# A change to a kernel

A Trainium2 kernel in Tile for eight cores. Each change is traced through the code before it is run; then its result is given, and at the end why.

## The inputs

From the reference program:

~~~python
kernel_name = 'mk_perceiver_d1_seqx_r4_191c13'
~~~

The reference program's inputs, by name, type and shape, before any split over the cores:

~~~text
x: bfloat16 [128, 32, 1024]
ctx_1024: bfloat16 [128, 257, 256]
mask_SxS2_ff0: bfloat16 [32, 257]
L0_attn_Lambda_ri: bfloat16 [64, 2]
L0_attn_p_ri: bfloat16 [64, 2]
L0_attn_q_ri: bfloat16 [64, 2]
L0_attn_Vc_ri: bfloat16 [64, 64, 2]
L0_attn_Ct_ri: bfloat16 [1, 64, 2]
L0_attn_Bp: bfloat16 [64, 1]
L0_attn_D: bfloat16 [1]
L0_attn_log_step: bfloat16 [1]
L0_ffn_A_w: bfloat16 [512, 1024]
L0_ffn_B_w: bfloat16 [1024, 512]
L0_ffn_Wq_w: bfloat16 [16, 1024]
L0_ffn_keys: bfloat16 [64, 16]
~~~

## The kernel

This version passes the check below.

~~~python
import numpy as np
import ml_dtypes
import concourse.bass as bass
import concourse.tile as tile
from concourse import mybir
from concourse.kernels.custom_comms.operand import DstId, get_peer_info, remote_transfer
from concourse.libnrt import PhysicalAddress
A = mybir.AluOpType
F = mybir.ActivationFunctionType
AX = mybir.AxisListType
f32 = mybir.dt.float32
bf16 = mybir.dt.bfloat16
PSUM = bass.MemoryType.PSUM
NB = 16
NT = 4
EPS = 1e-5
def input_shard_spec():
    c = ("core_a", "core_b", "hbm")
    return {"x": (c, None, None), "ctx_1024": (c, None, None)}
def _consts():
    p = np.arange(128)
    ident = np.eye(128)
    onehot = (np.arange(256)[None, :] % 32 == p[:, None] % 32).astype(float)
    col = np.arange(32)
    indk = np.zeros((128, 4, 2, 32))
    for bi in range(4):
        for h in range(2):
            indk[:, bi, h, :] = col[None, :] == (bi * 8 + h * 4 + p[:, None] // 32)
    cb = np.concatenate([ident, onehot, indk.reshape(128, 256), np.kron(np.eye(4), np.eye(32)[::-1])], axis=1)
    k = np.arange(1024)
    phi = np.pi * k / 1024
    cos2 = np.cos(phi).reshape(2, 512)
    sin2 = np.sin(phi).reshape(2, 512)
    cosn = np.repeat(cos2, 64, axis=0)
    sinn = np.repeat(sin2, 64, axis=0)
    kk = 128 * np.arange(8)[None, :] + p[:, None]
    cosc = np.cos(np.pi * kk / 1024)
    ph = 2 * np.pi * kk[:, None, :] * (np.arange(8)[None, :, None] + 0.5) / 1024
    er, ei = np.cos(ph), np.sin(ph)
    e = np.zeros((128, 2, 8, 2, 8))
    e[:, 0, :, 0, :] = er
    e[:, 0, :, 1, :] = -ei
    e[:, 1, :, 0, :] = ei
    e[:, 1, :, 1, :] = er
    ang = 2 * np.pi * np.outer(p, p) / 128
    dc = np.cos(ang) / 1024
    ds = -np.sin(ang) / 1024
    tri = (p[:, None] < p[None, :]).astype(float)
    cf = np.concatenate([cosn, sinn, cosc, e.reshape(128, 256), dc, ds, tri], axis=1)
    return cb.astype(ml_dtypes.bfloat16), cf.astype(np.float32)
def kernel(tc, ins, outs):
    nc = tc.nc
    V, S, T, G = nc.vector, nc.scalar, nc.tensor, nc.gpsimd
    x, ctx, mask = ins["x"], ins["ctx_1024"], ins["mask_SxS2_ff0"]
    out = outs[0]
    cb_np, cf_np = _consts()
    cb_d = nc.inline_tensor(cb_np, name="const_b")
    cf_d = nc.inline_tensor(cf_np, name="const_f")
    from contextlib import ExitStack
    with ExitStack() as es:
        sb1 = es.enter_context(tc.tile_pool(name="sb1", bufs=1))
        sb2 = es.enter_context(tc.tile_pool(name="sb2", bufs=2))
        sb3 = es.enter_context(tc.tile_pool(name="sb3", bufs=3))
        psc = es.enter_context(tc.tile_pool(name="psc", bufs=2, space=PSUM))
        pmm = es.enter_context(tc.tile_pool(name="pmm", bufs=1, space=PSUM))
        pff = es.enter_context(tc.tile_pool(name="pff", bufs=1, space=PSUM))
        p1 = es.enter_context(tc.tile_pool(name="p1", bufs=1, space=PSUM))
        dr = es.enter_context(tc.tile_pool(name="dr", bufs=1, space=bass.MemoryType.DRAM))
        every = sb1.tile([128, 7, NT, 1024], bf16, name="every")
        xf = x[:, :, :].flatten_outer_dims()
        xt = [sb1.tile([128, 1024], bf16, name=f"x{t}") for t in range(NT)]
        cn = []
        def load_ctx(t, parts, extra=None):
            c = sb1.tile([128, 4, 2, 256], bf16, name=f"ctx{t}", tag="cx", bufs=3)
            cn.append(c)
            n = 4 // parts
            for i in range(parts):
                nc.sync.dma_start(
                    out=c[:, i * n:(i + 1) * n].rearrange("p b c f -> p b (c f)"),
                    in_=ctx[t * 4 + i * n:t * 4 + (i + 1) * n, 0:256, :].rearrange("b (p c) f -> p b (c f)", c=2))
                if extra is not None and i == 0:
                    nc.sync.dma_start(out=extra[:], in_=mask[:, :].unsqueeze(0).broadcast_to([4, 32, 257]))
        prm_b = sb1.tile([64, 6], bf16, name="prm_b")
        lam_b = sb1.tile([64, 2], bf16, name="lam_b")
        vc_b = sb1.tile([64, 64, 2], bf16, name="vc_b")
        bp_b = sb1.tile([64, 64], bf16, name="bp_b")
        ls_b = sb1.tile([64, 1], bf16, name="ls_b")
        d_b = sb1.tile([1, 1], bf16, name="d_b")
        cb = sb1.tile([128, 768], bf16, name="cb")
        cf = sb1.tile([128, 1672], f32, name="cf")
        warm = sb1.tile([1, 1], f32, name="warm")
        V.memset(warm[:], 0.0)
        v256 = sb1.tile([32, NT, 33], bf16, name="v256")
        V.memset(v256[:], 1.0)
        ctl = sb1.tile([NB, 256], bf16, name="ctl")
        nc.scalar.dma_start(out=xt[0][:, 512:1024], in_=xf[0:128, 512:1024])
        S.activation(warm[:], warm[:], F.Exp)
        nhalf = sb1.tile([128, 1], f32, name="nhalf")
        V.memset(nhalf[:], -0.5)
        mrep = sb1.tile([128, 257], bf16, name="mrep")
        nc.sync.dma_start(out=xt[0][:, 0:512], in_=xf[0:128, 0:512])
        nc.sync.dma_start(out=cb[:], in_=cb_d[:, :])
        load_ctx(0, 4, mrep)
        nc.scalar.dma_start(out=vc_b[:], in_=ins["L0_attn_Vc_ri"][:, :, :])
        nc.scalar.dma_start(out=bp_b[:], in_=ins["L0_attn_Bp"][:, :].rearrange("n o -> o n").broadcast_to([64, 64]))
        nc.scalar.dma_start(out=prm_b[:, 0:2], in_=ins["L0_attn_Ct_ri"][0, :, :])
        nc.scalar.dma_start(out=cf[:, 0:1024], in_=cf_d[:, 0:1024])
        nc.gpsimd.dma_start(out=prm_b[:, 2:4], in_=ins["L0_attn_q_ri"][:, :])
        nc.gpsimd.dma_start(out=prm_b[:, 4:6], in_=ins["L0_attn_p_ri"][:, :])
        nc.gpsimd.dma_start(out=lam_b[:], in_=ins["L0_attn_Lambda_ri"][:, :])
        nc.gpsimd.dma_start(out=ls_b[:], in_=ins["L0_attn_log_step"][:].unsqueeze(0).broadcast_to([64, 1]))
        nc.gpsimd.dma_start(out=ctl[:], in_=ctx[:, 256, :])
        def load_v256(eng, t):
            eng.dma_start(
                out=v256[:, t, 0:32],
                in_=ctx[t * 4:t * 4 + 4, 256, :].rearrange("b (g d) -> b g d", d=32))
        load_v256(nc.gpsimd, 0)
        ident = cb[:, 0:128]
        onehot = cb[:, 128:384]
        flip = cb[:, 640:768]
        indk = cb[:, 384:640].rearrange("p (b h c) -> p b h c", b=4, h=2)
        a_n = sb1.tile([128, 4, 1024], bf16, name="a_n")
        b_n = sb1.tile([128, 8, 512], bf16, name="b_n")
        wq = sb1.tile([16, 1024], bf16, name="wq")
        ky = sb1.tile([64, 16], bf16, name="ky")
        nc.sync.dma_start(out=xt[1][:], in_=xf[128:256, :])
        load_ctx(1, 1)
        nc.sync.dma_start(out=cf[:, 1024:1672], in_=cf_d[:, 1024:1672])
        nc.sync.dma_start(out=d_b[:], in_=ins["L0_attn_D"][:].unsqueeze(0))
        for t in range(1, NT):
            load_v256(nc.sync, t)
        nc.sync.dma_start(out=a_n[:], in_=ins["L0_ffn_A_w"][:, :].rearrange("(j p) m -> p j m", p=128))
        nc.sync.dma_start(out=wq[:], in_=ins["L0_ffn_Wq_w"][:, :])
        nc.sync.dma_start(out=ky[:], in_=ins["L0_ffn_keys"][:, :])
        nc.sync.dma_start(out=b_n[:], in_=ins["L0_ffn_B_w"][:, :].rearrange("(j p) m -> p j m", p=128))
        for t in range(2, NT):
            nc.sync.dma_start(out=xt[t][:], in_=xf[t * 128:(t + 1) * 128, :])
            load_ctx(t, 1)
        v33 = [sb1.tile([128, 4, 2, 8, 33], bf16, name=f"v33_{t}") for t in range(2)]
        for t in range(2):
            V.memset(v33[t][:, :, :, :, 32:33], 1.0)
        ones = sb1.tile([128, 1], bf16, name="ones")
        V.memset(ones[:], 1.0)
        mz = sb1.tile([128, 32], bf16, name="mz")
        V.memset(mz[:], 0.0)
        mrows = [sb1.tile([128, 128], bf16, name=f"mrow{i}") for i in range(2)]
        for m in mrows:
            V.memset(m[:], 0.0)
        crow = sb1.tile([128, 1024], bf16, name="crow")
        V.memset(crow[:], 0.0)
        k256 = sb1.tile([128, 2, NB], bf16, name="k256")
        def tail_keys():
            V.tensor_copy(mz[0:32, :], mrep[0:32, 256:257].broadcast_to([32, 32]))
            ptl = p1.tile([128, 2, NB], bf16, name="ptl", tag="tr")
            for h in range(2):
                T.transpose(ptl[:, h], ctl[:, h * 128:(h + 1) * 128], ident[0:NB, 0:NB])
            V.tensor_copy(k256[:], ptl[:])
        kd = sb1.tile([128, NT, 4, 2, 32], bf16, name="kd")
        vd = sb1.tile([32, 2, 4, 8, 33], bf16, name="vd")
        def tails_k(t):
            for h in range(2):
                (V if t == 0 else G).tensor_tensor(
                    kd[:, t, :, h, :], indk[:, :, h, :],
                    k256[:, h, t * 4:t * 4 + 4].unsqueeze(2).broadcast_to([128, 4, 32]), A.mult)
        def tails_v(t):
            G.tensor_tensor(
                vd[:, t % 2].rearrange("p b g e -> p (b g) e"),
                ident[0:32, 0:32].unsqueeze(2).broadcast_to([32, 32, 33]),
                v256[:, t, :].unsqueeze(1).broadcast_to([32, 32, 33]), A.mult)
        def rstd_of(mv, name, scale=1.0):
            ve = sb3.tile([128, 2], f32, name=name, tag="rstd")
            if scale == 1.0:
                V.tensor_scalar(ve[:, 0:1], mv[:, 1:2], EPS, None, A.add)
            else:
                V.tensor_scalar(ve[:, 0:1], mv[:, 1:2], EPS, scale, A.add, A.mult)
            G.tensor_tensor(ve[:, 1:2], ve[:, 0:1], nhalf[:], A.pow)
            return ve[:, 1:2]
        def stats(src, name):
            st = sb3.tile([128, 2, 6], f32, name=name + "s", tag="bst")
            for i in range(2):
                V.bn_stats(st[:, i], src[:, i * 512:(i + 1) * 512])
            mv = sb3.tile([128, 2], f32, name=name + "m", tag="bmv")
            V.bn_aggr(mv[:], st[:])
            return mv
        rcs = sb1.tile([128, 16, 8], f32, name="rcs")
        xp, qT, et, kT, ex, an, x1T = {}, {}, {}, {}, {}, {}, {}
        qs = {}
        def q_stats(t):
            mv = stats(xt[t], f"q{t}")
            rs = rstd_of(mv, f"qr{t}", 32.0)
            xp[t] = sb2.tile([128, 2, 4, 4, 32], bf16, name="xp", bufs=3)
            for h in range(2):
                (V if t == 0 else G).tensor_copy(xp[t][:, h], xt[t][:, h * 512:(h + 1) * 512].rearrange("p (g r d) -> p r g d", g=4, r=4))
            qs[t] = (mv, rs)
        def q_norm(t):
            mv, rs = qs[t]
            qn = sb2.tile([128, 1024], bf16, name="qn", bufs=1)
            V.tensor_scalar(qn[:], xp[t][:].rearrange("p h r g d -> p (h r g d)"), mv[:, 0:1], rs, A.subtract, A.mult)
            qs[t] = qn
        def q_trans(t):
            pq = p1.tile([128, 2, 4, 128], bf16, name="pq", tag="tr")
            qv = qs[t][:].rearrange("p (h r k) -> p h r k", h=2, r=4)
            for h in range(2):
                for r in range(4):
                    T.transpose(pq[:, h, r], qv[:, h, r], ident)
            qT[t] = sb2.tile([128, 2, 4, 128], bf16, name="qT")
            V.tensor_copy(qT[t][:, 0], pq[:, 0])
            S.copy(qT[t][:, 1], pq[:, 1])
        def q_tail(t, safe=False):
            pe = p1.tile([32, 128], f32, name="pe", tag="tr")
            T.matmul(pe[:], lhsT=mz[:], rhs=onehot[:, 0:128], start=True, stop=False)
            for bi in range(4):
                for h in range(2):
                    T.matmul(pe[:].rearrange("p (r s) -> p r s", r=4), lhsT=kd[:, t, bi, h, :],
                             rhs=qT[t][:, h, :, bi * 32:bi * 32 + 32], start=False, stop=(bi == 3 and h == 1 and not safe))
            if safe:
                for bi in range(4):
                    T.matmul(pe[:], lhsT=place[:, 24 - 8 * bi:56 - 8 * bi], rhs=nmT[4 * t + bi][0:8, :], start=False,
                             stop=(bi == 3))
            et[t] = sb2.tile([32, 128], bf16, name="et")
            S.activation(et[t][:], pe[:], F.Exp)
        def keys(i):
            t, bi = divmod(i, 4)
            pk = p1.tile([128, 2, 256], bf16, name="pk", tag="tr")
            for h in range(2):
                for c in range(2):
                    T.transpose(pk[:, h, c * 128:(c + 1) * 128], cn[t][:, bi, c, h * 128:(h + 1) * 128], ident)
            kT[i] = sb2.tile([128, 2, 256], bf16, name="kT", bufs=3)
            (S.copy if i in (2, 4) else V.tensor_copy)(kT[i][:], pk[:])
        def vals(i):
            t, bi = divmod(i, 4)
            G.tensor_copy(v33[t % 2][:, bi, :, :, 0:32], cn[t][:, bi].rearrange("p c (g d) -> p c g d", d=32))
        pss = {}
        def scores(i, safe=False):
            t, bi = divmod(i, 4)
            ps = [psc.tile([128, 2, 2, 2, 128], f32, name="ps") for _ in range(2)]
            for c in range(2):
                for g in range(4):
                    lo = 32 * g
                    T.matmul(ps[g // 2][:, g % 2, :, c, :], lhsT=mrep[lo:lo + 32, c:256:2],
                             rhs=onehot[lo:lo + 32, :].rearrange("p (h k) -> p h k", h=2),
                             start=(c == 0), stop=False, skip_group_check=True)
            for c in range(2):
                for h in range(2):
                    for g in range(4):
                        lo = 32 * g
                        T.matmul(ps[g // 2][:, g % 2, h, c, :].rearrange("p (r s) -> p r s", r=4),
                                 lhsT=kT[i][lo:lo + 32, h, c * 128:(c + 1) * 128],
                                 rhs=qT[t][lo:lo + 32, h, :, bi * 32:bi * 32 + 32],
                                 start=False, stop=(c == 1 and h == 1 and not safe), skip_group_check=True)
            if safe:
                for c in range(2):
                    for h in range(2):
                        for g in range(4):
                            T.matmul(ps[g // 2][:, g % 2, h, c, :], lhsT=select[:, 4 * h + g, :], rhs=nmT[i][:],
                                     start=False, stop=(c == 1 and h == 1), skip_group_check=True)
            pss[i] = ps
        def expo(i, gp):
            e = sb3.tile([128, 2, 2, 2, 128], bf16, name="e", bufs=4)
            S.activation(e[:], pss[i][gp][:], F.Exp)
            ex[i, gp] = e
        nmT = {}
        place = select = None
        def max_setup():
            nonlocal place, select
            place = sb1.tile([8, 56], bf16, name="place")
            V.memset(place[:], 0.0)
            V.tensor_copy(place[:, 24:32], ident[0:8, 0:8])
            select = sb1.tile([128, 8, 128], bf16, name="select", tag="s4a")
            V.tensor_copy(select[:], ident[:, 0:8].unsqueeze(2).broadcast_to([128, 8, 128]))
        def maxes(i):
            t, bi = divmod(i, 4)
            qb = sb1.tile([128, 2, 4, 32], bf16, name="qb", tag="s4b")
            V.tensor_copy(qb[:], qT[t][:, :, :, bi * 32:bi * 32 + 32])
            m8 = sb1.tile([128, 8], f32, name="m8", tag="s4c")
            for h in range(2):
                for g in range(4):
                    lo = 32 * g
                    pm = p1.tile([128, 257], f32, name="pmax", tag="pv")
                    for c in range(2):
                        T.matmul(pm[:, c * 128:(c + 1) * 128], lhsT=onehot[lo:lo + 32, 0:128],
                                 rhs=mrep[lo:lo + 32, c:256:2], start=(c == 0), stop=False, skip_group_check=True)
                    T.matmul(pm[:, 256:257], lhsT=onehot[lo:lo + 32, 0:128], rhs=mrep[lo:lo + 32, 256:257],
                             start=False, stop=False, skip_group_check=True)
                    lq = qb[lo:lo + 32, h].rearrange("p r s -> p (r s)")
                    T.matmul(pm[:, 0:256], lhsT=lq, rhs=kT[i][lo:lo + 32, h, :], start=False, stop=False,
                             skip_group_check=True)
                    T.matmul(pm[:, 256:257], lhsT=lq, rhs=k256[lo:lo + 32, h, i:i + 1], start=False, stop=True,
                             skip_group_check=True)
                    V.tensor_reduce(m8[:, 4 * h + g:4 * h + g + 1], pm[:], AX.X, A.max)
            mb = sb1.tile([128, 8], bf16, name="m8b", tag="s4d")
            V.tensor_scalar(mb[:], m8[:], -1.0, None, A.mult)
            pt = p1.tile([8, 128], bf16, name="pmt", tag="tr")
            T.transpose(pt[:], mb[:], ident)
            nmT[i] = sb1.tile([128, 128], bf16, name=f"nmT{bi}", tag=f"nmT{bi}")
            V.memset(nmT[i][:], 0.0)
            V.tensor_copy(nmT[i][0:8, :], pt[:])
        pvs = {}
        def values(i, gp):
            t, bi = divmod(i, 4)
            if gp == 0:
                pv = pvs[i] = p1.tile([128, 8, 33], f32, name="pv", tag="pv")
                T.matmul(pv[:], lhsT=et[t][:], rhs=vd[:, t % 2, bi], start=True, stop=False, skip_group_check=True)
            pv = pvs[i]
            for g2 in range(2):
                for h in range(2):
                    g = h * 4 + gp * 2 + g2
                    for c in range(2):
                        T.matmul(pv[:, g, :], lhsT=ex[i, gp][:, g2, h, c, :], rhs=v33[t % 2][:, bi, c, g, :],
                                 start=False, stop=(gp == 1 and g2 == 1 and h == 1 and c == 1),
                                 skip_group_check=True)
            if gp == 0:
                return
            rc = rcs[:, i]
            V.reciprocal(rc, pv[:, :, 32])
            an[i] = sb1.tile([128, 8, 32], bf16, name=f"an{bi}", tag=f"an{bi}", bufs=2)
            V.tensor_tensor(an[i][:], pv[:, :, 0:32], rc.unsqueeze(2).broadcast_to([128, 8, 32]), A.mult)
        toep = sb1.tile([128, 1024], bf16, name="toep")
        def s4_gen():
            cosn, sinn = cf[:, 0:512], cf[:, 512:1024]
            cosc = cf[:, 1024:1032]
            ec = cf[:, 1032:1288].rearrange("p (o i) -> p o i", o=16)
            dc, ds = cf[:, 1288:1416], cf[:, 1416:1544]
            tri = cf[:, 1544:1672]
            eye2 = sb1.tile([64, 128], f32, name="eye2")
            G.tensor_copy(eye2[:].rearrange("p (c j) -> p c j", c=2),
                          ident[0:64, 0:64].unsqueeze(1).broadcast_to([64, 2, 64]))
            w = sb1.tile([64, 128], f32, name="s4w")
            G.tensor_tensor(w[:].rearrange("p (c j) -> p c j", c=2),
                            vc_b[:].rearrange("p j c -> p c j"),
                            bp_b[:].unsqueeze(1).broadcast_to([64, 2, 64]), A.mult)
            X = sb1.tile([64, 2, 2], f32, name="s4X")
            Y = sb1.tile([64, 2, 2], f32, name="s4Y")
            V.tensor_reduce(Y[:, 0, :], w[:].rearrange("p (c j) -> p c j", c=2), AX.X, A.add)
            G.tensor_copy(X[:], prm_b[:, 0:4].rearrange("p (a c) -> p a c", a=2))
            G.tensor_copy(Y[:, 1, :], prm_b[:, 4:6])
            prm = sb1.tile([64, 20], f32, name="prm")
            t1 = sb1.tile([64, 2, 2, 2], f32, name="s4t1")
            t2 = sb1.tile([64, 2, 2, 2], f32, name="s4t2")
            for i, tt in ((0, t1), (1, t2)):
                G.tensor_tensor(tt[:].rearrange("p a b c -> p a (b c)"),
                                X[:, :, i:i + 1].broadcast_to([64, 2, 4]),
                                Y[:].rearrange("p b c -> p (b c)").unsqueeze(1).broadcast_to([64, 2, 4]), A.mult)
            vm = prm[:, 0:16].rearrange("p (m a b c) -> p m a b c", m=2, a=2, b=2)
            G.tensor_tensor(vm[:, 0, :, :, 0], t1[:, :, :, 0], t2[:, :, :, 1], A.add)
            G.tensor_tensor(vm[:, 0, :, :, 1], t1[:, :, :, 1], t2[:, :, :, 0], A.subtract)
            G.tensor_copy(vm[:, 1, :, :, 0], vm[:, 0, :, :, 1])
            G.tensor_scalar(vm[:, 1, :, :, 1], vm[:, 0, :, :, 0], -1.0, None, A.mult)
            G.tensor_scalar(prm[:, 16:17], lam_b[:, 0:1], -1.0, None, A.mult)
            G.tensor_copy(prm[:, 17:18], lam_b[:, 1:2])
            ex = sb1.tile([64, 1], f32, name="s4ex")
            S.activation(ex[:], ls_b[:], F.Exp, scale=-1.0)
            G.tensor_scalar(prm[:, 18:19], ex[:], 2.0, None, A.mult)
            yield
            pp = pmm.tile([128, 19], f32, name="pp", tag="mm")
            T.matmul(pp[:], lhsT=eye2[:], rhs=prm[:, 0:19], start=True, stop=True)
            pm = sb1.tile([128, 19], f32, name="pm")
            V.tensor_copy(pm[:], pp[:])
            a = sb1.tile([128, 512], f32, name="s4a")
            b = sb1.tile([128, 512], f32, name="s4b")
            c = sb1.tile([128, 512], f32, name="s4c")
            d = sb1.tile([128, 512], f32, name="s4d")
            S.activation(a[:], cosn, F.Copy, scale=pm[:, 16:17])
            S.activation(c[:], cosn, F.Copy, scale=pm[:, 17:18])
            V.scalar_tensor_tensor(b[:], sinn, pm[:, 18:19], c[:], A.mult, A.subtract)
            yield
            S.activation(c[:], a[:], F.Square)
            S.activation(d[:], b[:], F.Square)
            V.tensor_tensor(d[:], d[:], c[:], A.add)
            yield
            ts = sb1.tile([128, 8, 8], f32, name="s4ts")
            pt = [pmm.tile([128, 4, 8], f32, name="pt0", tag="mm"), pff.tile([128, 4, 8], f32, name="pt1", tag="ff")]
            def recip(q):
                cols = slice(q * 128, (q + 1) * 128)
                V.reciprocal(c[:, cols], d[:, cols])
                G.tensor_tensor(a[:, cols], a[:, cols], c[:, cols], A.mult)
                G.tensor_tensor(b[:, cols], b[:, cols], c[:, cols], A.mult)
            def fold(q):
                for ab, part in ((a, slice(0, 8)), (b, slice(8, 16))):
                    for h in range(2):
                        lo = 64 * h
                        T.matmul(pt[h][:, q, :], lhsT=ab[lo:lo + 64, q * 128:(q + 1) * 128], rhs=pm[lo:lo + 64, part],
                                 start=(q == 0 and ab is a), stop=(q == 3 and ab is b), skip_group_check=True)
            recip(0)
            yield
            recip(1)
            yield
            recip(2)
            fold(0)
            yield
            recip(3)
            fold(1)
            yield
            fold(2)
            yield
            fold(3)
            for h in range(2):
                V.tensor_copy(ts[:, h * 4:h * 4 + 4, :], pt[h][:])
            z = sb1.tile([128, 12, 8], f32, name="s4z")
            ar = sb1.tile([128, 2, 8], f32, name="s4ar")
            def tx(i):
                return ts[:, :, 2 * i:2 * i + 2].rearrange("p o c -> p c o")
            def both(v):
                return v.unsqueeze(1).broadcast_to([128, 2, 8])
            def m(o, p, q, op=A.mult):
                G.tensor_tensor(o, p, q, op)
            m(z[:, 0:2], tx(3), both(cosc))
            G.tensor_scalar(z[:, 0], z[:, 0], 1.0, None, A.add)
            m(z[:, 4:6], tx(1), both(ts[:, :, 4]))
            m(z[:, 6:8], tx(1), both(ts[:, :, 5]))
            m(z[:, 2:4], z[:, 0:2], z[:, 0:2])
            m(z[:, 8], z[:, 4], z[:, 7], A.subtract)
            m(z[:, 9], z[:, 5], z[:, 6], A.add)
            m(z[:, 2], z[:, 2], z[:, 3], A.add)
            m(z[:, 4:6], z[:, 8:10], both(z[:, 0]))
            V.reciprocal(z[:, 3], z[:, 2])
            m(z[:, 6:8], z[:, 8:10], both(z[:, 1]))
            m(z[:, 8], z[:, 4], z[:, 7], A.add)
            m(z[:, 9], z[:, 5], z[:, 6], A.subtract)
            m(z[:, 2], z[:, 3], cosc)
            m(z[:, 8:10], z[:, 8:10], both(z[:, 2]))
            m(ar[:], tx(0), z[:, 8:10], A.subtract)
            pb = sb1.tile([128, 16, 16], f32, name="s4pb")
            G.tensor_tensor(pb[:], ec, ar[:].rearrange("p a b -> p (a b)").unsqueeze(1).broadcast_to([128, 16, 16]),
                            A.mult)
            yield
            bs = sb1.tile([128, 16], f32, name="s4bs")
            V.tensor_reduce(bs[:], pb[:], AX.X, A.add)
            pkk = pmm.tile([128, 8], f32, name="pkk", tag="mm")
            T.matmul(pkk[:], lhsT=dc, rhs=bs[:, 0:8], start=True, stop=False)
            T.matmul(pkk[:], lhsT=ds, rhs=bs[:, 8:16], start=False, stop=True)
            ks = sb1.tile([128, 8], f32, name="ks")
            V.tensor_copy(ks[:], pkk[:])
            V.tensor_tensor(ks[0:1, 0:1], ks[0:1, 0:1], d_b[:], A.add)
            kb = sb1.tile([128, 8], bf16, name="kb")
            V.tensor_copy(kb[:], ks[:])
            kpad = dr.tile([1, 1536], bf16, name="kpad")
            zr = sb1.tile([1, 512], bf16, name="zr")
            G.memset(zr[:], 0.0)
            nc.sync.dma_start(out=kpad[:, 0:512], in_=zr[:])
            nc.sync.dma_start(out=kpad[0, 512:1536].rearrange("(p e) -> p e", e=8), in_=kb[:])
            base = kpad[:]
            hank = sb1.tile([128, 1024], bf16, name="hank", tag="s4d")
            for g in range(4):
                src = bass.AP(base.tensor, base.offset + 512 - 31 - 128 * g, [[1, 32], [1, 1024]])
                nc.sync.dma_start(out=hank[32 * g:32 * g + 32, :], in_=src)
            cs = sb1.tile([128, 4, 8], f32, name="cs")
            G.tensor_copy(cs[:, 0], kb[:])
            for j, st in enumerate((1, 2, 4)):
                G.tensor_copy(cs[:, j + 1, 0:st], cs[:, j, 0:st])
                G.tensor_tensor(cs[:, j + 1, st:8], cs[:, j, st:8], cs[:, j, 0:8 - st], A.add)
            yield
            pc = pmm.tile([128, 1], f32, name="pc", tag="mm")
            T.matmul(pc[:], lhsT=tri, rhs=cs[:, 3, 7:8], start=True, stop=True)
            cr = sb1.tile([128, 1], f32, name="cr")
            V.tensor_copy(cr[:], pc[:])
            crb = sb1.tile([128, 8], bf16, name="crb")
            V.tensor_scalar(crb[:], cs[:, 3], cr[:], None, A.add)
            nc.sync.dma_start(out=crow[0:1, :].rearrange("a (p e) -> a p e", e=8), in_=crb[:])
            for h in range(2):
                ph = pmm.tile([128, 512], f32, name="ph", tag="mm")
                T.matmul(ph[:], lhsT=flip, rhs=hank[:, h * 512:(h + 1) * 512], start=True, stop=True)
                (S.copy if h else V.tensor_copy)(toep[:, h * 512:(h + 1) * 512], ph[:])
        def conv(po, lhs, h, last=True, part=None):
            n = 0 if part != 1 else 1
            for hh in range(h + 1) if part is None else (part,):
                for r in range(4):
                    off = 512 * (h - hh) - 32 * r
                    if off >= 0:
                        o, w = po[:, :], toep[:, off:off + 512]
                    else:
                        o, w = po[:, -off:512], toep[:, 0:512 + off]
                    T.matmul(o, lhsT=lhs(hh, r), rhs=w, start=(n == 0), stop=(last and hh == h and r == 3),
                             skip_group_check=True)
                    n += 1
        aT = sb1.tile([128, 8, 512], bf16, name="aT")
        bT = sb1.tile([128, 4, 1024], bf16, name="bT")
        wT = sb1.tile([128, 8, 64], bf16, name="wT")
        def weights_gen():
            ac = a_n
            am = sb1.tile([128, 8], f32, name="am")
            for j in range(4):
                S.activation(aT[:, 2 * j:2 * j + 2, :].rearrange("p a b -> p (a b)"), a_n[:, j], F.Copy, scale=-1.0 / 1024, accum_out=am[:, j:j + 1])
                yield
                pw = pff.tile([128, 8, 128], bf16, name="pw2", tag="ff")
                for i in range(8):
                    T.transpose(pw[:, i], b_n[:, i, j * 128:(j + 1) * 128], ident)
                V.tensor_scalar(bT[:, j, :], pw[:].rearrange("p j n -> p (j n)"), 2.0, None, A.mult)
                yield
            for j in range(4):
                V.tensor_scalar(ac[:, j], a_n[:, j], am[:, j:j + 1], None, A.add)
            yield
            for m2 in range(4):
                pw = pff.tile([128, 2, 4, 128], bf16, name="pw", tag="ff")
                for i in range(2):
                    for j in range(4):
                        T.transpose(pw[:, i, j], ac[:, j, (m2 * 2 + i) * 128:(m2 * 2 + i + 1) * 128], ident)
                S.copy(aT[:, m2 * 2:m2 * 2 + 2, :], pw[:].rearrange("p i j n -> p i (j n)"))
                yield
            pk = pff.tile([16, 64], bf16, name="pkey", tag="ff")
            T.transpose(pk[:], ky[:], ident[0:64, 0:64])
            kyT = sb1.tile([16, 64], bf16, name="kyT")
            V.tensor_copy(kyT[:], pk[:])
            wc = wq
            S.activation(wT[0:16].rearrange("p m e -> p (m e)"), wq[:, 0:512], F.Copy, scale=-1.0 / 1024, accum_out=am[0:16, 5:6])
            S.activation(wT[0:16].rearrange("p m e -> p (m e)"), wq[:, 512:1024], F.Copy, scale=-1.0 / 1024, accum_out=am[0:16, 6:7])
            V.tensor_tensor(am[0:16, 4:5], am[0:16, 5:6], am[0:16, 6:7], A.add)
            V.tensor_scalar(wc[:], wq[:], am[0:16, 4:5], None, A.add)
            yield
            pw = pff.tile([128, 8, 64], f32, name="pwt", tag="ff")
            for m in range(8):
                T.matmul(pw[:, m], lhsT=wc[:, m * 128:(m + 1) * 128], rhs=kyT[:], start=(m == 0), stop=(m == 7),
                         skip_group_check=True)
            V.tensor_copy(wT[:], pw[:])
        x2s, st2s = {}, {}
        def rest1(t):
            x1 = sb2.tile([128, 2, 4, 128], bf16, name="x1T")
            xv = xp[t][:].rearrange("p h r g d -> p h r (g d)")
            for h in range(2):
                px = pmm.tile([128, 4, 128], f32, name="px", tag="mm")
                for r in range(4):
                    T.matmul(px[:, r, :], lhsT=xv[:, h, r], rhs=ident, start=(r == 0), stop=False,
                             skip_group_check=True)
                for bi in range(4):
                    T.matmul(px[:, :, bi * 32:bi * 32 + 32],
                             lhsT=an[4 * t + bi][:, h * 4:h * 4 + 4, :],
                             rhs=ident.rearrange("p (r s) -> p r s", r=4), start=False, stop=(bi == 3),
                             skip_group_check=True)
                S.copy(x1[:, h], px[:])
                yield
            x1s = sb2.tile([128, 1024], bf16, name="x1s", bufs=2)
            st = sb3.tile([128, 2, 6], f32, name="c_st", tag="bst")
            for h in range(2):
                pi = pmm.tile([128, 512], f32, name="pi", tag="mm")
                pv_ = pi[:].rearrange("p (g r d) -> p r g d", g=4, r=4)
                for r in range(4):
                    T.matmul(pv_[:, r], lhsT=x1[:, h, r, :], rhs=ident.rearrange("p (g d) -> p g d", g=4),
                             start=(r == 0), stop=(r == 3), skip_group_check=True)
                S.copy(x1s[:, h * 512:(h + 1) * 512], pi[:])
                V.bn_stats(st[:, h], x1s[:, h * 512:(h + 1) * 512])
                if h == 0:
                    yield
            mv = sb3.tile([128, 2], f32, name="c_mv", tag="bmv")
            V.bn_aggr(mv[:], st[:])
            mb = sb2.tile([128, 1], bf16, name="mb")
            V.tensor_scalar(mb[:], mv[:, 0:1], -1.0, None, A.mult)
            rs = rstd_of(mv, f"cr{t}")
            yield
            x2 = x2s[t] = sb2.tile([128, 1024], bf16, name="x2", bufs=2)
            st2 = sb3.tile([128, 2, 6], f32, name="f_st", tag="bst2", bufs=2)
            for h in range(2):
                p = pmm.tile([128, 512], f32, name="po", tag="mm")
                conv(p, lambda hh, r: x1[:, hh, r, :], h, last=False, part=0)
                if h == 0:
                    mean_row(t, mb)
                yield
                if h == 1:
                    conv(p, lambda hh, r: x1[:, hh, r, :], h, last=False, part=1)
                T.matmul(p[:], lhsT=mrows[t % 2][:], rhs=crow[:, h * 512:(h + 1) * 512], start=False, stop=True,
                         skip_group_check=True)
                V.scalar_tensor_tensor(x2[:, h * 512:(h + 1) * 512], p[:], rs, x1s[:, h * 512:(h + 1) * 512],
                                       A.mult, A.add)
                V.bn_stats(st2[:, h], x2[:, h * 512:(h + 1) * 512])
                if h == 0:
                    yield
            st2s[t] = st2
        def mean_row(t, mb):
            pm_ = p1.tile([1, 128], f32, name="pmean", tag="tr")
            T.matmul(pm_[:], lhsT=mb[:], rhs=ident, start=True, stop=True)
            V.tensor_copy(mrows[t % 2][0:1, :], pm_[:])
        def rest2(t, send=None, store=None):
            x2 = x2s[t]
            u2T = sb2.tile([128, 8, 128], bf16, name="u2T", bufs=1)
            pu = pff.tile([128, 8, 128], bf16, name="pu", tag="ff")
            for m in range(8):
                T.transpose(pu[:, m], x2[:, m * 128:(m + 1) * 128], ident)
            S.copy(u2T[:, 0:4], pu[:, 0:4])
            V.tensor_copy(u2T[:, 4:8], pu[:, 4:8])
            mv2 = sb3.tile([128, 2], f32, name="f_mv", tag="bmv2", bufs=2)
            V.bn_aggr(mv2[:], st2s[t][:])
            rs2 = rstd_of(mv2, f"fr{t}")
            yield
            psr = pff.tile([128, 64], f32, name="psr", tag="ff")
            for m in range(8):
                T.matmul(psr[:], lhsT=u2T[:, m], rhs=wT[:, m], start=(m == 0), stop=(m == 7))
            s0 = sb2.tile([128, 64], f32, name="s0")
            V.tensor_copy(s0[:], psr[:])
            yield
            r8 = sb2.tile([128, 16], f32, name="r8")
            s1 = sb2.tile([128, 64], f32, name="s1")
            s2 = sb2.tile([128, 64], f32, name="s2")
            nm = sb2.tile([128, 4], f32, name="nm")
            V.max(r8[:, 0:8], s0[:])
            V.scalar_tensor_tensor(nm[:, 0:1], r8[:, 0:1], -1.0, rs2, A.mult, A.mult)
            eg = sb2.tile([128, 64], f32, name="eg")
            S.activation(eg[:], s0[:], F.Exp, bias=nm[:, 0:1], scale=rs2)
            V.match_replace(s1[:], r8[:, 0:8], s0[:], -3e38)
            V.max(r8[:, 8:16], s1[:])
            V.match_replace(s2[:], r8[:, 8:16], s1[:], -3e38)
            gt = sb2.tile([128, 64], f32, name="gt")
            V.scalar_tensor_tensor(gt[:], s2[:], -3e38, eg[:], A.is_le, A.mult, accum_out=nm[:, 1:2])
            V.reciprocal(nm[:, 2:3], nm[:, 1:2])
            V.tensor_tensor(nm[:, 3:4], nm[:, 2:3], rs2, A.mult)
            pz = pff.tile([128, 512], f32, name="pz", tag="ff")
            for m in range(4):
                T.matmul(pz[:], lhsT=u2T[:, m], rhs=aT[:, m], start=(m == 0), stop=False)
            yield
            for m in range(4, 8):
                T.matmul(pz[:], lhsT=u2T[:, m], rhs=aT[:, m], start=False, stop=(m == 7))
            zg = sb2.tile([128, 64, 8], bf16, name="zg")
            V.scalar_tensor_tensor(zg[:], pz[:].rearrange("p (e k) -> p e k", k=8), nm[:, 3:4],
                                   gt[:].unsqueeze(2).broadcast_to([128, 64, 8]), A.mult, A.mult)
            yield
            zf = zg[:].rearrange("p e k -> p (e k)")
            pzt = pff.tile([128, 4, 128], bf16, name="pzt", tag="ff")
            for n in range(4):
                T.transpose(pzt[:, n], zf[:, n * 128:(n + 1) * 128], ident)
            zT = sb2.tile([128, 4, 128], bf16, name="zT")
            V.tensor_copy(zT[:], pzt[:])
            yield
            o = sb2.tile([128, 1024], bf16, name="o")
            for h in range(2):
                pf = pff.tile([128, 512], f32, name="pf", tag="ff")
                for n in range(4):
                    T.matmul(pf[:], lhsT=zT[:, n], rhs=bT[:, n, h * 512:(h + 1) * 512], start=(n == 0), stop=(n == 3))
                V.tensor_tensor(o[:, h * 512:(h + 1) * 512], pf[:], x2[:, h * 512:(h + 1) * 512], A.add)
                if t == NT - 1 and store is not None:
                    send(t, o, h, NT - 1 + h)
                    store()
                yield
            if t < NT - 1 or store is None:
                send(t, o, slice(0, 2), t)
        of = out[:, :, :].flatten_outer_dims().rearrange("(r t p) (h f) -> t p r h f", r=8, p=128, h=2)
        late = []
        total = []
        flags = sb1.tile([128, 8, 1], f32, name="flags")
        redo = nc.dram_tensor("redo", [8, 128, NT * 1024], bf16, kind="Internal")
        phys = {}
        for k in range(128):
            pa = PhysicalAddress.from_phys(k)
            phys[pa.to_logical()] = pa
        with tc.collective(replica_groups=[list(range(8))], shared_outs=[every[:], flags[:], redo[:]], sems=NT + 3) as cc, \
                tc.manual_schedule():
            def send(t, o, h, k):
                cols = slice(0, 1024) if isinstance(h, slice) else slice(h * 512, (h + 1) * 512)
                pat = of[t].rearrange("p r h f -> p r (h f)")[:, :, cols]
                if k == 0:
                    cc.wait_entry_barrier(synchronizes=[every[:]])
                for arm in tc.SwitchCoreId([mybir.EngineType.Pool], n=128):
                    rank = arm.logical % 8
                    base = arm.logical - rank
                    if rank:
                        peer = get_peer_info(arm.pa, phys[base])
                        cc.remote_dma_fused([remote_transfer(
                            dst_ids=[DstId(rid=phys[base].rid, pnc=phys[base].pnc)],
                            dma_engine_mask=peer.peer_dma_mask, remote_sem=cc.sems[k].sem,
                            src=o[:, cols], dst=every[:, rank - 1, t, cols])])
                late.append((k, pat, o[:, cols], every[:, :, t, cols]))
            def store():
                while late:
                    k, pat, own, got = late.pop(0)
                    for arm in tc.SwitchCoreId([mybir.EngineType.Pool, mybir.EngineType.SP], n=128):
                        if arm.logical % 8 == 0:
                            inc = sum(get_peer_info(phys[arm.logical + q], arm.pa).peer_dma_mask.bit_count()
                                      for q in range(1, 8))
                            cc.wait_inc(cc.sems[k], inc, acquire=[got])
                            nc.sync.dma_start(out=pat[:, 0], in_=own)
                            nc.sync.dma_start(out=pat[:, 1:8], in_=got)
            def nxt(it):
                return next(it, None)
            s4 = s4_gen()
            wts = weights_gen()
            q_stats(0)
            q_norm(0)
            keys(0)
            nxt(s4)
            q_trans(0)
            vals(0)
            r1 = r2 = iter(())
            s4_at = {(0, 1), (0, 3), (1, 1), (1, 3), (2, 1), (2, 3), (3, 1), (3, 3), (5, 1), (7, 1)}
            def s4_step(i, p):
                if (i, p) in s4_at:
                    nxt(s4)
            for i in range(27):
                t, bi = divmod(i, 4)
                live = i < 16
                if live:
                    scores(i)
                if i == 0:
                    tail_keys()
                    tails_k(0)
                s4_step(i, 1)
                nxt(r1)
                if live:
                    expo(i, 0)
                if i == 1:
                    q_tail(0)
                    tails_v(0)
                if i + 1 < 16:
                    keys(i + 1)
                    vals(i + 1)
                if 4 <= i < 9:
                    nxt(wts)
                nxt(r2)
                if bi == 3 and t + 1 < NT:
                    q_trans(t + 1)
                if 1 <= i <= 16:
                    values(i - 1, 0)
                s4_step(i, 3)
                if bi == 1:
                    for _ in r1:
                        pass
                    r1 = rest1(t - 1) if 1 <= t <= 4 else iter(())
                nxt(r1)
                if live:
                    expo(i, 1)
                if 1 <= i <= 16:
                    values(i - 1, 1)
                if 4 <= i < 9:
                    nxt(wts)
                s4_step(i, 4)
                if bi == 1:
                    for _ in r2:
                        pass
                    r2 = rest2(t - 2, send, store) if 2 <= t <= 5 else iter(())
                nxt(r2)
                if 4 <= i < 9:
                    nxt(wts)
                if bi == 0 and 0 < t < NT:
                    q_tail(t)
                if bi == (1 if t else 0) and t + 1 < NT:
                    q_stats(t + 1)
                if bi == 2 and t + 1 < NT:
                    q_norm(t + 1)
                if bi == 3 and t + 1 < NT:
                    tails_k(t + 1)
                    tails_v(t + 1)
                if i == 16:
                    c1 = sb1.tile([128, 128], f32, name="c1", tag="s4a")
                    c2 = sb1.tile([128, 128], f32, name="c2", tag="s4b")
                    bad = sb1.tile([128, 2], f32, name="bad")
                    rf = rcs[:].rearrange("p i g -> p (i g)")
                    V.tensor_scalar(c1[:], rf, 1e-15, None, A.is_ge)
                    V.scalar_tensor_tensor(c2[:], rf, 1e15, c1[:], A.is_le, A.mult, accum_out=bad[:, 0:1])
                    V.tensor_scalar(bad[:, 0:1], bad[:, 0:1], -1.0, 128.0, A.mult, A.add)
                    on = sb1.tile([128, 128], f32, name="on", tag="s4c")
                    V.memset(on[:], 1.0)
                if i == 17:
                    pb = p1.tile([128, 1], f32, name="pbad", tag="tr")
                    T.matmul(pb[:], lhsT=on[:], rhs=bad[:, 0:1], start=True, stop=True)
                    V.tensor_copy(bad[:, 1:2], pb[:])
                if i == 18:
                    inc = cc.remote_dma_broadcast_einops(flags[:], bad[:, 1:2], remote_sem=cc.sems[NT + 1],
                                                         repeat="R p f -> S p R f")
                    cc.wait_inc(cc.sems[NT + 1], inc, acquire=[flags[:]])
                if i == 22:
                    fm = sb1.tile([128, 1], f32, name="fm")
                    V.tensor_reduce(fm[:], flags[:].rearrange("p r f -> p (r f)"), AX.X, A.max)
                    fi = sb1.tile([128, 1], mybir.dt.int32, name="fi")
                    V.tensor_copy(fi[:], fm[:])
                if bi == 2:
                    store()
            for _ in r2:
                pass
            store()
            anybad = nc.values_load(fi[0:1, 0:1], min_val=0, max_val=16384)
            with tc.If(anybad > 0):
                max_setup()
                del cn[:]
                for t in range(NT):
                    load_ctx(t, 1)
                    q_stats(t)
                    q_norm(t)
                    q_trans(t)
                    tails_k(t)
                    tails_v(t)
                    for i in range(4 * t, 4 * t + 4):
                        keys(i)
                        maxes(i)
                    q_tail(t, True)
                    for i in range(4 * t, 4 * t + 4):
                        keys(i)
                        vals(i)
                        scores(i, True)
                        for gp in range(2):
                            expo(i, gp)
                        for gp in range(2):
                            values(i, gp)
                    for _ in rest1(t):
                        pass
                    def resend(t, o, h, k):
                        return cc.remote_dma_broadcast_einops(
                            redo[:, :, t * 1024:(t + 1) * 1024], o[:], remote_sem=cc.sems[NT + 2],
                            repeat="R p f -> S R p f")
                    o_t = []
                    for _ in rest2(t, lambda *a: o_t.append(a)):
                        pass
                    total.append(resend(*o_t[0]))
                cc.wait_inc(cc.sems[NT + 2], sum(total), acquire=[redo[:, :, :]])
                for t in range(NT):
                    nc.sync.dma_start(out=of[t].rearrange("p r h f -> p r (h f)"),
                                      in_=redo[:, :, t * 1024:(t + 1) * 1024].rearrange("r p f -> p r f"))
~~~

## The check

Each version is built for the chip and then run in the instruction-level simulator with its race detector on. The run must end, and the outputs must be finite and agree with the reference within bounds. A version can fail by a data race, a semaphore race, a deadlock, NaN or inf, wrong values, a read of memory that it has not written, or a refusal by the build. The simulator fills memory that was never written with NaN and refuses most reads of bytes that still belong to an earlier tile. Tile gives a tile its slot at its first write; tiles of one tag take their slots in the order in which the code first writes them, while other ready work may be reordered; a deadlock over slots is found when the kernel is built.

## Change 1, to the kernel above

~~~diff
--- before.py
+++ after.py
@@ -204,8 +204,7 @@
                 for r in range(4):
                     T.transpose(pq[:, h, r], qv[:, h, r], ident)
             qT[t] = sb2.tile([128, 2, 4, 128], bf16, name="qT")
-            V.tensor_copy(qT[t][:, 0], pq[:, 0])
-            S.copy(qT[t][:, 1], pq[:, 1])
+            V.tensor_copy(qT[t][:], pq[:])
         def q_tail(t, safe=False):
             pe = p1.tile([32, 128], f32, name="pe", tag="tr")
             T.matmul(pe[:], lhsT=mz[:], rhs=onehot[:, 0:128], start=True, stop=False)
@@ -226,7 +225,7 @@
                 for c in range(2):
                     T.transpose(pk[:, h, c * 128:(c + 1) * 128], cn[t][:, bi, c, h * 128:(h + 1) * 128], ident)
             kT[i] = sb2.tile([128, 2, 256], bf16, name="kT", bufs=3)
-            (S.copy if i in (2, 4) else V.tensor_copy)(kT[i][:], pk[:])
+            V.tensor_copy(kT[i][:], pk[:])
         def vals(i):
             t, bi = divmod(i, 4)
             G.tensor_copy(v33[t % 2][:, bi, :, :, 0:32], cn[t][:, bi].rearrange("p c (g d) -> p c g d", d=32))
@@ -360,12 +359,12 @@
             b = sb1.tile([128, 512], f32, name="s4b")
             c = sb1.tile([128, 512], f32, name="s4c")
             d = sb1.tile([128, 512], f32, name="s4d")
-            S.activation(a[:], cosn, F.Copy, scale=pm[:, 16:17])
-            S.activation(c[:], cosn, F.Copy, scale=pm[:, 17:18])
+            G.tensor_scalar(a[:], cosn, pm[:, 16:17], None, A.mult)
+            V.tensor_scalar(c[:], cosn, pm[:, 17:18], None, A.mult)
             V.scalar_tensor_tensor(b[:], sinn, pm[:, 18:19], c[:], A.mult, A.subtract)
             yield
-            S.activation(c[:], a[:], F.Square)
-            S.activation(d[:], b[:], F.Square)
+            G.tensor_tensor(c[:], a[:], a[:], A.mult)
+            V.tensor_tensor(d[:], b[:], b[:], A.mult)
             V.tensor_tensor(d[:], d[:], c[:], A.add)
             yield
             ts = sb1.tile([128, 8, 8], f32, name="s4ts")
@@ -677,7 +676,7 @@
             q_trans(0)
             vals(0)
             r1 = r2 = iter(())
-            s4_at = {(0, 1), (0, 3), (1, 1), (1, 3), (2, 1), (2, 3), (3, 1), (3, 3), (5, 1), (7, 1)}
+            s4_at = {(0, 4), (1, 4), (2, 1), (2, 4), (3, 1), (3, 4), (4, 1), (4, 4), (5, 4), (7, 1)}
             def s4_step(i, p):
                 if (i, p) in s4_at:
                     nxt(s4)
@@ -689,13 +688,13 @@
                 if i == 0:
                     tail_keys()
                     tails_k(0)
+                    tails_v(0)
                 s4_step(i, 1)
                 nxt(r1)
                 if live:
                     expo(i, 0)
                 if i == 1:
                     q_tail(0)
-                    tails_v(0)
                 if i + 1 < 16:
                     keys(i + 1)
                     vals(i + 1)
~~~

### Trace

1. The diff, hunk by hunk.
 - `q_trans`: the two half copies of `pq` (tag `tr`) into `qT[t]` become one VectorE copy.
 - `keys`: `kT[i]` from `pk` is always copied on VectorE.
 - `s4_gen`, second segment: `a` moves from ScalarE to GpSimd and `c` to VectorE, with scalars `pm[:, 16:17]` and `pm[:, 17:18]`.
 - `s4_gen`, third segment: the squares into `c` and `d` move to GpSimd and VectorE.
 - `s4_at`: ten new positions, which move the writes of `pp`, `pt0`, `pkk`, `pc`, `ph` (pmm tag `mm`) and `pt1` (pff tag `ff`).
 - Loop: `tails_v(0)` moves from i=1 to i=0 (`vd[:, 0]`, `v256[:, 0]`).

2. `V.tensor_copy(qT[t][:], pq[:])`. Both are [128, 2, 4, 128] bf16. `pq` holds 1024 × 2 = 2048 bytes per partition, one bank. VectorE may read PSUM at any dtype, and the output is in SBUF. All eight transposes precede the copy and Tile orders them. The same bytes are written, so this closes.

3. `V.tensor_copy(kT[i][:], pk[:])` touches only i=2 and i=4. `pk` is [128, 2, 256] bf16, 1024 bytes. VectorE already did this for the other i. The reader `scores(i)` follows. Closed.

4. New operands in segment 2: `G.tensor_scalar(a[:], cosn, pm[:, 16:17], None, A.mult)`. Does GpSimd meet PSUM? `pm` is the sb1 copy made by `V.tensor_copy(pm[:], pp[:])`, `cosn` is a slice of `cf` in SBUF, and `a` is in SBUF. The scalar is [128, 1] float32, one value per partition. Columns 16 and 17 come out of `pp`, whose rhs is `prm[:, 0:19]`; 16 is written from `lam_b[:, 0:1]` and 17 from `lam_b[:, 1:2]`. The values equal those of the Copy activations. VectorE then reads `c` in its own next instruction to make `b`; the Trainium skill's VectorE page says that a same-engine read after a write needs a semaphore, and Tile generates those from its access history.

5. Segment 3: `G.tensor_tensor(c[:], a[:], a[:], A.mult)`. Could this overwrite `c` while VectorE still reads it for `b`? That is a write after a read across engines on a tracked tile, so a wait is generated. After `d = b*b`, `d += c` needs GpSimd's `c`, which is also tracked. Values stay the squares. Closed.

6. `tails_v(0)` at i=0 reads `v256[:, 0, :]`, which has the memset of ones and `load_v256(nc.gpsimd, 0)`, both traced before the loop, and `ident` from `cb`. `vd[:, 0]` is first read by `values(0, 0)` at i=1. No earlier reader of that half exists. Closed.

7. Is the count of `s4_at` right? Resumptions of `s4_gen` needed: ten yields make eleven segments. `nxt(s4)` before the loop runs segment 1. The ten new positions run segments 2 to 11: (0,4)=2, (1,4)=3, (2,1)=4, (2,4)=5, (3,1)=6, (3,4)=7, (4,1)=8, (4,4)=9, (5,4)=10, (7,1)=11. All use p in 1, 3, 4, which have calls. `toep` is written in segment 11 at i=7, p=1. `rest1(0)` starts at i=5 after p=3: trip 5 gives px h=0; trip 6 gives px h=1, then pi h=0; trip 7 gives pi h=1 after p=1, then the first `conv`. So `toep` precedes its reader.

8. Tag `mm`, one buffer. `pt0` is first written by `fold(0)` in segment 6 at (3,1) and last read in segment 9 at (4,4). Does anything else take `mm` in that span? `rest1` is first created at i=5, and `pp` ended at (0,4). At (5,4), `pkk` follows a px that `rest1` has already copied out before yielding. No clash.

9. Tag `ff`, one buffer. `pt1` is `pff.tile([128, 4, 8], f32, name="pt1", tag="ff")`, first written by `fold(0)` at (3,1). `fold(1)` runs at (3,4), `fold(2)` at (4,1), and `fold(3)` with the read `V.tensor_copy(ts[:, h * 4:h * 4 + 4, :], pt[h][:])` at (4,4). Who else writes `ff` before then? `weights_gen` is stepped three times in trip 4, under `if 4 <= i < 9:`.
 - First step, after `vals(5)`: the activation into `aT` for j=0, then a yield. No PSUM.
 - Second step, after `values(3, 1)`: `pw = pff.tile([128, 8, 128], bf16, name="pw2", tag="ff")` and eight `T.transpose(pw[:, i], ...)`. This writes tag `ff`.
 - Only after that comes `s4_step(i, 4)`, which runs `fold(3)`.

10. Is `pt1` free at that second step? It has received q=0, 1 and 2. Its q=3 matmuls, `stop=(q == 3 and ab is b)`, and its copy into `ts` are still to come in the code. The slot is released after all accessors. So `pw2`'s first transpose needs the release of `pt1`, which needs `fold(3)` on TensorE and then the copy on VectorE.

11. Can `fold(3)` go ahead of `pw2`? Its inputs `a`, `b`, `pm` are ready after `recip(3)` in segment 7, so data alone would allow it. The loop, however, stands under `tc.manual_schedule()`, whose name points to the written order being kept. In that order the transposes come first on TensorE, and `fold(3)` sits behind them on the same in-order stream. The Trainium skill's TensorE page states that matmuls start and finish in program order and only weight loads are pulled ahead, so hardware would not lift `fold(3)` past them. The cycle is `pw2` on the release of `pt1`, and the release on `fold(3)` behind `pw2`. How strictly the manual schedule holds the order is not printed.

12. Check against the earlier positions: segment 9 stood at (3,3), so `pt1` was copied out before trip 4 and `ff` was free for `pw2`. The change carries `fold(3)` one half trip past that point.

13. Weighing. Copies, engine moves, the moved `tails_v(0)` and the segment count close on their lines. The fault left is the single `ff` slot, held by `pt1` across the first write of `pw2` with `pt1`'s last writes queued behind it. If the written order is kept, it holds on every schedule and appears as a slot deadlock at build time, ahead of any run. The one escape is a scheduler that moves `fold(3)` ahead of the blocked transposes. The forecast is a deadlock.

Verdict before the run: it deadlocks (chance of passing: 19 in 100).

### Result

The version deadlocked.

~~~text
concourse.bass_interp.DeadlockException: Deadlock detected!
Tile pw2_627 (needed by I-628, InstMatmult from kernel.py::486) is waiting for a slot of tag 'ff' of pool 'pff' (bufs=1); all of that tag's slots are held by pt1_433.
If the tiles on a line above must be live at the same time, raise bufs= for their tag or give some of them another tag.
Core 0, ins I-629, InstMatmult from kernel.py::486 deadlocked waiting for instruction I-628, InstMatmult from kernel.py::486 to start in instruction I-629
Core 0, ins I-630, InstMatmult from kernel.py::486 deadlocked waiting for instruction I-629, InstMatmult from kernel.py::486 to start in instruction I-630
Core 0, ins I-632, InstMatmult from kernel.py::486 deadlocked waiting for instruction I-631, InstMatmult from kernels/tile_own_c
~~~

## Trying a fix

Steps 9 and 10 found it: `pw2_627` waits in I-628 for the one `ff` slot that `pt1_433` holds, and I-629 queues behind it. The message's last line is cut. Segment 9 must precede the second weights step; `(4, 3)` supplies that and keeps the other moves.

~~~diff
--- before.py
+++ after.py
@@ -677,5 +677,5 @@
             vals(0)
             r1 = r2 = iter(())
-            s4_at = {(0, 4), (1, 4), (2, 1), (2, 4), (3, 1), (3, 4), (4, 1), (4, 4), (5, 4), (7, 1)}
+            s4_at = {(0, 4), (1, 4), (2, 1), (2, 4), (3, 1), (3, 4), (4, 1), (4, 3), (5, 4), (7, 1)}
             def s4_step(i, p):
                 if (i, p) in s4_at:
~~~

With `(4, 3)`, `fold(3)` and both copies into `ts` precede `pw2`; the weights step before them writes no PSUM. Ten positions still run ten segments. `pt0` leaves `mm` before `rest1` starts, `pkk` follows a copied `px`, and `toep` is ready at (7, 1). No space is added. The remaining risk is a fault in the moved engine work that the build failure hid, such as the GpSimd pointer scalar, but its operands are all in SBUF. Chance of passing: 90 in 100.

The patched version passed the check.

The pass confirms that with `(4, 3)` the build completes and the other hunks pass together; none was tested alone, and the patched version was not run on a chip. The patch cures the fault for the check and gives up one move: segment 9 no longer stands at `(4, 4)`. Swapping the second `nxt(wts)` with `s4_step(i, 4)` is another place to mend, untried.

## Why change 1 failed

A slot of a tag with one buffer passes on only after its tile's last access; that is Tile's rule, and the message does not state it. No access to the old tile may then be written behind the next tile's first write on the same engine, or depend on work that is, when `tc.manual_schedule()` keeps the written order, as the deadlock suggests. Before the change, segment 9 at `(3, 3)` had emptied `pt1` before `weights_gen` began.

On a chip. The build stops while the instructions are being ordered, so no program exists and nothing reaches a chip.

The trace in hindsight. Steps 9 and 10 decided it, and the patched version, which moves only segment 9, passed. The order of the segments in step 7 holds.

Step 1 is false where it lists `pc` and `ph` among the moved writes: both belong to segment 11, which stands at (7,1) before and after the change. Its "ten new positions" are ten in all, of which seven are new: (2,1), (3,1) and (7,1) were in the set before.

Step 12 is false in "one half trip past that point" if the point is the earlier position: segment 9 moves from (3,3) to (4,4), a little over one trip, and lands directly after the second weight step.

Step 11 rested partly on a guess, that `tc.manual_schedule()` keeps the written order. The deadlock fits that, and no scheduler escape occurred. The trace named no second fault, and the run of the patched version showed none.

To carry over. When generator steps are moved in a hand-ordered schedule, list for each single-buffer tag the first write and last access of each tile at the new positions, and check that no other tile of that tag is first written in between.
